# A change to a kernel

A Trainium2 kernel in raw Bass. Each change is traced through the code before it is run; then its result is given, and at the end why.

## The inputs

From the reference program:

~~~python
kernel_name = 'mk_adj_resnorm_d4_adj_128_167b89'
~~~

The reference program's inputs, by name, type and shape:

~~~text
x: float32 [64, 256, 128]
adj: float32 [256, 256]
L0_gnn_q: float32 [128, 128]
L0_gnn_k: float32 [128, 128]
L0_gnn_v: float32 [128, 128]
L1_gnn_w3_w: float32 [128, 256]
L1_gnn_w3_b: float32 [128]
L1_gnn_u3_w: float32 [128, 128]
L1_gnn_u3_b: float32 [128]
L1_gnn_w4_w: float32 [128, 256]
L1_gnn_w4_b: float32 [128]
L1_gnn_w5_w: float32 [128, 256]
L1_gnn_w5_b: float32 [128]
L1_gnn_u5_w: float32 [128, 128]
L1_gnn_u5_b: float32 [128]
L2_gnn_weight_1: float32 [128, 128, 7]
L3_gnn_psi_w: float32 [128, 128]
L3_gnn_psi_b: float32 [128]
L3_gnn_phi1_w: float32 [256, 128]
L3_gnn_phi1_b: float32 [128]
L3_gnn_phi2_w: float32 [128, 128]
L3_gnn_phi2_b: float32 [128]
~~~

## The kernel

This version passes the check below. Parts that the changes do not touch are left out, as marked.

~~~python
from contextlib import ExitStack
import concourse.bass as bass
from concourse import mybir
ALU = mybir.AluOpType
ACT = mybir.ActivationFunctionType
F32 = mybir.dt.float32
F32R = mybir.dt.float32r
EPS = 1e-5
def wait_count(eng, sem, count):
    if not isinstance(count, int) or count > 0:
        eng.wait_ge(sem, count)
def weave(first, second, behind):
    at = None
    for s in first:
        if at is None and s >= behind[0]:
            at = next(second)
        while at is not None and at < len(behind) and behind[at] <= s:
            at = next(second)
        yield s
    yield from second
def adj_resnorm_d4_kernel(nc, t, out):
    BATCHES, N, D = t["x"].shape
    assert D == 128 and N == 256
    KC = N // 128
    GB = 2
    TILES = GB * KC
    COLS = GB * N
    GROUPS = BATCHES // GB
    STEPS = 5
    SCORE = 1.0 / (8.0 * float(D) ** 0.5)
    x_view = t["x"].rearrange("b (c p) d -> p (b c) d", p=128)
    out_view = out.rearrange("b (c p) d -> p (b c) d", p=128)
    with ExitStack() as top:
        def keep(name, shape, dt=F32):
            return top.enter_context(nc.sbuf_tensor(name, shape, dt))
        psum = top.enter_context(nc.psum_tensor("psum", [128, 8, 512], F32))
        x1_dram = nc.dram_tensor("x1_dram", [GROUPS, 128, COLS], F32, kind="Internal").ap()
        h_dram = nc.dram_tensor("h_dram", [GROUPS, 128, COLS], F32, kind="Internal").ap()
# ... lines 39 to 71 left out
                def _(sp):
                    both = weave(attention["sync"](sp), gated["sync"](sp), [31])
                    for _ in weave(both, conv["sync"](sp), [150, 150, 159, 162]):
                        pass
                @block.gpsimd
                def _(pool):
                    both = weave(attention["gpsimd"](pool), gated["gpsimd"](pool), [31, 32, 33, 34])
                    for _ in weave(both, conv["gpsimd"](pool), [155, 159, 162]):
                        pass
                @block.tensor
                def _(pe):
                    both = weave(attention["tensor"](pe), gated["tensor"](pe), [31, 32, 33, 34])
                    for _ in weave(both, conv["tensor"](pe), [154, 158, 162]):
                        pass
                @block.scalar
                def _(act):
                    both = weave(attention["scalar"](act), gated["scalar"](act), [31, 32, 33, 34])
                    for _ in weave(both, conv["scalar"](act), [154, 156, 158, 160, 162]):
                        pass
                @block.vector
                def _(dve):
                    both = weave(attention["vector"](dve), gated["vector"](dve), [31.5, 32.5, 33.5, 34.5])
                    for _ in weave(both, conv["vector"](dve), [154, 158, 162]):
                        pass
def combine_stats(dve, stats, moments, parts, var_eps, parts_done, terms_done, var_done, n):
    D = 128
    dve.tensor_tensor(moments[:, :, :], stats[:, :, 0:3], stats[:, :, 3:6], ALU.add)
    dve.tensor_tensor(parts[:, 0, :], stats[:, :, 1], stats[:, :, 4], ALU.subtract).then_inc(parts_done, 1)
    dve.wait_ge(parts_done, n + 1)
    dve.tensor_scalar(parts[:, 1, :], moments[:, :, 2], 1.0 / D, EPS, ALU.mult, ALU.add)
    dve.scalar_tensor_tensor(out=parts[:, 2, :], in0=parts[:, 0, :], scalar=0.25, in1=parts[:, 0, :],
                             op0=ALU.mult, op1=ALU.mult)
    dve.tensor_scalar(moments[:, :, 1], moments[:, :, 1], -0.5, None, ALU.mult).then_inc(terms_done, 1)
    dve.wait_ge(terms_done, n + 1)
    dve.tensor_tensor(var_eps, parts[:, 1, :], parts[:, 2, :], ALU.add).then_inc(var_done, 1)
def attention_layer(nc, t, psum, env, ctx):
    KC, N, D, GB, TILES, COLS, GROUPS = (env[k] for k in ("KC", "N", "D", "GB", "TILES", "COLS", "GROUPS"))
# ... lines 109 to 112 left out
    wg_hi, wg_lo, ug_hi, ug_lo, psi_row = (env[k] for k in ("wg_hi", "wg_lo", "ug_hi", "ug_lo", "psi_row"))
    wc_hi, wc_lo, phi1m_hi, phi1m_lo, phi1x_hi, phi1x_lo = (
        env[k] for k in ("wc_hi", "wc_lo", "phi1m_hi", "phi1m_lo", "phi1x_hi", "phi1x_lo"))
    U, R = 8, 4
    LAG_S, LAG_MASK, LAG_OUT, LAG_COMBINE, LAG_NORM, LAG_STORE = 1, 2, 3, 4, 5, 6
    PEELED = 1
    def sb(name, shape, dt=F32):
        return ctx.enter_context(nc.sbuf_tensor(name, shape, dt))
    def sem(name):
        return ctx.enter_context(nc.semaphore(name))
    x_in = sb("x_in", [128, U, TILES, D])
    x_t = sb("x_t", [128, 2, COLS])
    xt_hi = sb("xt_hi", [128, 2, COLS], F32R)
    xt_lo = sb("xt_lo", [128, 2, COLS], F32R)
    p_hi = sb("p_hi", [128, 2, COLS], F32R)
    p_lo = sb("p_lo", [128, 2, COLS], F32R)
    qk_hi = sb("qk_hi", [128, D], F32R)
    qk_lo = sb("qk_lo", [128, D], F32R)
    shift = sb("shift", [128, 2, TILES])
    HALF = TILES // 2
    xv = sb("xv", [128, R, TILES, 132])
    cap = sb("cap", [128, 2 * COLS])
    e = sb("e", [128, R, TILES, N])
    y = sb("y", [128, R, TILES, D])
    x1 = sb("x1", [128, 2, TILES, D])
    den = sb("den", [128, 2, TILES])
    stats = sb("stats", [128, 2, TILES, 6])
    mv = sb("mv", [128, 2, TILES, 2])
    negmean = sb("negmean", [128, 2, TILES])
    rstd = sb("rstd", [128, 2, TILES])
    var_eps = sb("var_eps", [128, 2, TILES])
    minus_half = sb("minus_half", [128, TILES])
    half_set, var_done = sem("half_set"), sem("var_done")
    idle = sb("idle", [128, COLS], mybir.dt.bfloat16)
    idle_set = sem("idle_set")
    q_in, k_in = sb("q_in", [128, D]), sb("k_in", [128, D])
    qk_t = sb("qk_t", [128, 2, D])
    w_in = sb("w_in", [128, 3, 2 * D])
    u_in = sb("u_in", [128, 2, D])
    w_sum = sb("w_sum", [128, 3, D])
    w_dif = sb("w_dif", [128, D])
    conv_in = sb("conv_in", [128, D * 7])
    wcat = sb("wcat", [128, 4, D])
    phi1m = sb("phi1m", [128, D])
    phi1x = sb("phi1x", [128, D])
    row_in = sb("row_in", [128, 1, D])
    row_hi = sb("row_hi", [128, 1, D], F32R)
    B_XT, B_P, B_XV, B_S, B_O = 0, 1, 3, 4, 6
    x_loaded = [sem(f"x_loaded{i}") for i in range(U)]
    x1_out = [sem(f"x1_out{i}") for i in range(2)]
    ones_set = sem("ones_set")
    xt_mm, p_mm, xv_mm, s_mm, o_mm = (sem(n) for n in ("xt_mm", "p_mm", "xv_mm", "s_mm", "o_mm"))
    xt_done, xt_hi_done, xt_lo_done, p_hi_done, p_lo_done, xv_done, cap_done, exp_done = (
        sem(n) for n in ("xt_done", "xt_hi_done", "xt_lo_done", "p_hi_done", "p_lo_done", "xv_done", "cap_done", "exp_done"))
    shift_done, x1_half_done, qk_hi_done = sem("shift_done"), sem("x1_half_done"), sem("qk_hi_done")
    e_done, den_done, y_done, stats_done, mv_done, rstd_done, x1_done = (
        sem(n) for n in ("e_done", "den_done", "y_done", "stats_done", "mv_done", "rstd_done", "x1_done"))
    qk_loaded, v_loaded, adj_loaded, w_loaded, conv_loaded, rows_loaded, rest_loaded = (
        sem(n) for n in ("qk_loaded", "v_loaded", "adj_loaded", "w_loaded", "conv_loaded", "rows_loaded", "rest_loaded"))
    ident_zero, ident_done, rows_clear = sem("ident_zero"), sem("ident_done"), sem("rows_clear")
    qk_turned, qk_t_done, qk_mm, qk_done, adj_turned, adj_t_done = (
        sem(n) for n in ("qk_turned", "qk_t_done", "qk_mm", "qk_done", "adj_turned", "adj_t_done"))
    phi1m_loaded, wcat_done, wc_hi_done = sem("phi1m_loaded"), sem("wcat_done"), sem("wc_hi_done")
    w_summed, w_ready, w_turned, w_hi_done, row_hi_done, row_lo_done = (
        sem(n) for n in ("w_summed", "w_ready", "w_turned", "w_hi_done", "row_hi_done", "row_lo_done"))
    B_QKT, B_QK, B_ADJ, B_U, B_W = 4, 5, 6, 7, 2
    def run(eng, slot, lags, between=None, second=None):
        for s in range(PEELED * U):
            slot(s // U, s % U)
            if second is not None:
                second(s // U, s % U)
            if between is not None:
                between(s)
        with eng.Fori(PEELED, GROUPS // U - 1) as it:
            for u in range(U):
                slot(it, u)
                if second is not None:
                    second(it, u)
        for s in range(GROUPS - U, GROUPS + lags):
            slot(s // U, s % U)
            if second is not None:
                yield s - 0.5
                second(s // U, s % U)
            yield s
    def live(it, u, lag):
        return not isinstance(it, int) or 0 <= it * U + u - lag < GROUPS
    def sync(sp):
        def slot(it, u):
# ... lines 201 to 204 left out
            if live(it, u, LAG_STORE):
# ... lines 206 to 208 left out
                sp.dma_start(x1_dram[bass.ds(n, 1), :, :].rearrange("o p c -> (o p) c"),
                             x1[:, q, :, :].rearrange("p i d -> p (i d)")).then_inc(x1_out[q], 16)
            if isinstance(it, int) and s == 0:
                sp.dma_start(adj_n[:, :, :], t["adj"].rearrange("(c p) m -> p c m", p=128)).then_inc(adj_loaded, 16)
# ... lines 213 to 216 left out
                    sp.dma_start(u_in[:, i, :], t[name]).then_inc(w_loaded, 16)
                for i, name in enumerate(("L1_gnn_w4_b", "L1_gnn_w3_b", "L1_gnn_w5_b", "L1_gnn_u3_b", "L1_gnn_u5_b")):
                    sp.dma_start(bias_cols[:, i:i + 1], t[name].rearrange("(p o) -> p o", o=1)).then_inc(w_loaded, 16)
            if isinstance(it, int) and s == 3:
                sp.dma_start(conv_in[:, :], t["L2_gnn_weight_1"].rearrange("i o k -> i (o k)")).then_inc(conv_loaded, 16)
                sp.wait_ge(rows_clear, 1)
                for row in (0, 32):
                    sp.dma_start(row_in[row:row + 1, 0, :], t["L3_gnn_psi_b"].rearrange("(o d) -> o d", o=1))\
                      .then_inc(rows_loaded, 16)
                sp.dma_start(env["psi"][:, :], t["L3_gnn_psi_w"]).then_inc(rest_loaded, 16)
                sp.dma_start(phi1m[:, :], t["L3_gnn_phi1_w"][0:D, :]).then_inc(phi1m_loaded, 16)
                sp.dma_start(env["phi2_b"][:, :], t["L3_gnn_phi2_b"].rearrange("(o d) -> o d", o=1).broadcast_to([128, D]))\
                  .then_inc(rest_loaded, 16)
                sp.dma_start(phi1x[:, :], t["L3_gnn_phi1_w"][D:2 * D, :]).then_inc(phi1m_loaded, 16)
                sp.dma_start(env["phi2"][:, :], t["L3_gnn_phi2_w"]).then_inc(rest_loaded, 16)
                sp.dma_start(bias_cols[:, 5:6], t["L3_gnn_phi1_b"].rearrange("(p o) -> p o", o=1)).then_inc(rest_loaded, 16)
        yield from run(sp, slot, LAG_STORE)
        sp.wait_ge(rest_loaded, 16 * 4)
        for q in range(2):
            sp.wait_ge(x1_out[q], 16 * GROUPS // 2)
    def gpsimd(pool):
        pool.memset(ident[:, :], 0.0).then_inc(ident_zero, 1)
        pool.wait_ge(ident_zero, 1)
        pool.affine_select(out=ident[:, :], in_=ident[:, :], compare_op=ALU.not_equal, fill=1.0, base=0,
                           pattern=[[-1, 128]], channel_multiplier=1).then_inc(ident_done, 1)
        pool.memset(row_in[:, :, :], 0.0).then_inc(rows_clear, 1)
        pool.memset(xv[:, :, :, D:D + 1], 1.0).then_inc(ones_set, 1)
        pool.memset(minus_half[:, :], -0.5).then_inc(half_set, 1)
        pool.memset(ones[:, :].bitcast(F32), 1.0)
        pool.wait_ge(half_set, 1)
        def prepare(s):
            if s == 0:
                pool.wait_ge(w_loaded, 16 * 10)
                for i, src in enumerate((1, 2, 0)):
                    op = pool.tensor_tensor(w_sum[:, i, :], w_in[:, src, 0:D], w_in[:, src, D:2 * D], ALU.add)
                op.then_inc(w_summed, 1)
                pool.wait_ge(w_summed, 1)
                pool.tensor_tensor(w_dif[:, :], w_sum[:, 2, :], w_sum[:, 0, :], ALU.subtract).then_inc(w_ready, 1)
                pool.tensor_tensor(bias_cols[:, 6:8], bias_cols[:, 0:2], bias_cols[:, 3:4].broadcast_to([128, 2]), ALU.add)
                pool.tensor_tensor(bias_cols[:, 8:9], bias_cols[:, 2:3], bias_cols[:, 4:5], ALU.add)
            if s == 1:
                pool.wait_ge(adj_loaded, 16)
                pool.tensor_tensor(adj_sq_hi[:, :, :], adj_n[:, :, :], adj_n[:, :, :], ALU.mult)
            if s == 2:
                pool.wait_ge(conv_loaded, 16)
                by_power = conv_in[:, :].rearrange("p (o k) -> p k o", k=7)
                pool.tensor_copy(wcat[:, 3, :], by_power[:, 0, :])
                for j in range(1, 4):
                    op = pool.tensor_tensor(wcat[:, 3 - j, :], by_power[:, j, :], by_power[:, j + 3, :], ALU.add)
                op.then_inc(wcat_done, 1)
            if s == 3:
                pool.wait_ge(wcat_done, 1)
                pool.tensor_copy(wc_hi[:, :, :], wcat[:, :, :]).then_inc(wc_hi_done, 1)
                pool.wait_ge(phi1m_loaded, 32)
                pool.tensor_copy(phi1m_hi[:, :], phi1m[:, :]).then_inc(wc_hi_done, 1)
                pool.tensor_copy(phi1x_hi[:, :], phi1x[:, :]).then_inc(wc_hi_done, 1)
                pool.wait_ge(rows_loaded, 32)
                pool.tensor_copy(row_hi[:, :, :], row_in[:, :, :]).then_inc(row_hi_done, 1)
            if s == 4:
                pool.wait_ge(wc_hi_done, 3)
                pool.tensor_tensor(wc_lo[:, :, :], wcat[:, :, :], wc_hi[:, :, :].bitcast(F32), ALU.subtract)
            if s == 5:
                pool.tensor_tensor(phi1m_lo[:, :], phi1m[:, :], phi1m_hi[:, :].bitcast(F32), ALU.subtract)
                pool.tensor_tensor(phi1x_lo[:, :], phi1x[:, :], phi1x_hi[:, :].bitcast(F32), ALU.subtract)
            if s == 6:
                wide = [128, TILES, D]
                pool.wait_ge(row_hi_done, 1)
                pool.tensor_tensor(psi_row[:, :, :], row_in[:, :, :].broadcast_to(wide),
                                   row_hi[:, :, :].bitcast(F32).broadcast_to(wide), ALU.subtract).then_inc(row_lo_done, 1)
                pool.wait_ge(row_lo_done, 1)
                pool.tensor_copy(psi_row[0:1, :, :], row_hi[0:1, :, :].bitcast(F32).broadcast_to([1, TILES, D]))
        def slot(it, u):
            s = it * U + u
            if live(it, u, 0):
                pool.wait_ge(xt_done, s + 1)
                wait_count(pool, s_mm, s - 1)
            if live(it, u, LAG_NORM):
                n, q = s - LAG_NORM, (u - LAG_NORM) % 2
                pool.wait_ge(rstd_done, n + 1)
                wait_count(pool, x1_half_done, n - 1)
                pool.tensor_tensor(shift[:, q, :], negmean[:, q, :], rstd[:, q, :], ALU.mult).then_inc(shift_done, 1)
            if live(it, u, 0):
                pool.tensor_copy(xt_hi[:, u % 2, :], x_t[:, u % 2, :]).then_inc(xt_hi_done, 1)
            if live(it, u, LAG_MASK):
                n, r = s - LAG_MASK, (u - LAG_MASK) % R
                pool.wait_ge(exp_done, n + 1)
                if isinstance(it, int) and n == 0:
                    pool.wait_ge(adj_t_done, 1)
                eb = e[:, r, :, :].rearrange("p (b k) n -> p b (k n)", b=GB)
                mask = adj_t[:, :, :].rearrange("p (o k) n -> p o (k n)", o=1).broadcast_to([128, GB, KC * N])
                pool.tensor_tensor(eb, eb, mask, ALU.mult).then_inc(e_done, 1)
            if live(it, u, LAG_COMBINE):
                n, q = s - LAG_COMBINE, (u - LAG_COMBINE) % 2
                pool.wait_ge(var_done, n + 1)
                wait_count(pool, x1_done, n - 1)
                wait_count(pool, x1_half_done, n - 1)
                pool.tensor_tensor(rstd[:, q, :], var_eps[:, q, :], minus_half[:, :], ALU.pow).then_inc(rstd_done, 1)
        yield from run(pool, slot, LAG_NORM, prepare)
    def tensor(pe):
        def slot(it, u):
            s = it * U + u
            if live(it, u, 0):
                pe.wait_ge(x_loaded[u], (it + 1) * 16)
                wait_count(pe, xt_lo_done, s)
                for i in range(TILES):
                    mm = pe.transpose(psum[:, B_XT, i * 128:(i + 1) * 128], x_in[:, u, i, :], ident[:, :])
                mm.then_inc(xt_mm, 1)
            if live(it, u, LAG_OUT):
                n, r = s - LAG_OUT, (u - LAG_OUT) % R
                pe.wait_ge(e_done, n + 1)
                pe.wait_ge(xv_done, n + 1)
                if isinstance(it, int) and n == 0:
                    pe.wait_ge(ones_set, 1)
                wait_count(pe, y_done, n)
                for b in range(GB):
                    for c in range(KC):
                        for k in range(KC):
                            mm = pe.matmul(psum[:, B_O + b, c * N:c * N + D + 1],
                                           e[:, r, b * KC + k, c * 128:(c + 1) * 128],
                                           xv[:, r, b * KC + k, 0:D + 1], start=(k == 0), stop=(k == KC - 1))
                mm.then_inc(o_mm, 1)
            if live(it, u, LAG_S):
                n, q = s - LAG_S, (u - LAG_S) % 2
                pe.wait_ge(p_lo_done, n + 1)
                wait_count(pe, cap_done, n)
                for b in range(GB):
                    for k in range(KC):
                        i = b * KC + k
                        dst = psum[:, B_S + b, k * N:(k + 1) * N]
                        tile, cols = slice(i * 128, (i + 1) * 128), slice(b * N, (b + 1) * N)
                        pe.matmul(dst, xt_hi[:, q, tile], p_hi[:, q, cols], start=True, stop=False)
                        pe.matmul(dst, xt_lo[:, q, tile], p_hi[:, q, cols], start=False, stop=False)
                        mm = pe.matmul(dst, xt_hi[:, q, tile], p_lo[:, q, cols], start=False, stop=True)
                mm.then_inc(s_mm, 1)
            if live(it, u, 0):
                pe.wait_ge(xt_done, s + 1)
# ... lines 353 to 358 left out
                mm.then_inc(xv_mm, 1)
                pe.wait_ge(xt_lo_done, s + 1)
                if isinstance(it, int) and s == 0:
                    pe.wait_ge(qk_done, 1)
                pe.matmul(psum[:, B_P, :], qk_hi[:, :], xt_hi[:, u % 2, :], start=True, stop=False)
                pe.matmul(psum[:, B_P, :], qk_lo[:, :], xt_hi[:, u % 2, :], start=False, stop=False)
                pe.matmul(psum[:, B_P, :], qk_hi[:, :], xt_lo[:, u % 2, :], start=False, stop=True).then_inc(p_mm, 1)
        def weights(s):
            if s != 1:
                return
            pe.wait_ge(w_ready, 1)
            for i in range(2):
                pe.transpose(psum[:, B_U, i * D:(i + 1) * D], u_in[:, i, :], ident[:, :])
            for i, w in enumerate((w_sum[:, 0, :], w_sum[:, 1, :], w_dif[:, :])):
                mm = pe.transpose(psum[:, B_W, i * D:(i + 1) * D], w, ident[:, :])
            mm.then_inc(w_turned, 1)
# ... lines 375 to 390 left out
    def scalar(act):
        def slot(it, u):
            s = it * U + u
            if live(it, u, LAG_S):
                n, q = s - LAG_S, (u - LAG_S) % 2
                act.wait_ge(p_mm, n + 1)
                wait_count(act, s_mm, n - 1)
                act.copy(p_hi[:, q, :], psum[:, B_P, :]).then_inc(p_hi_done, 1)
            if live(it, u, 0):
                act.wait_ge(xt_mm, s + 1)
                wait_count(act, xv_mm, s - 1)
                act.copy(x_t[:, u % 2, :], psum[:, B_XT, :]).then_inc(xt_done, 1)
            if live(it, u, LAG_MASK):
                n, r = s - LAG_MASK, (u - LAG_MASK) % R
                act.wait_ge(cap_done, n + 1)
                wait_count(act, o_mm, n - R + 1)
                act.activation(e[:, r, :, :].rearrange("p i n -> p (i n)"), cap[:, :], ACT.Exp,
                               scale=8.0).then_inc(exp_done, 1)
            if live(it, u, LAG_NORM):
                n, q = s - LAG_NORM, (u - LAG_NORM) % 2
                act.wait_ge(shift_done, n + 1)
                if not isinstance(it, int):
                    act.wait_ge(x1_out[q], it * (16 * U // 2) + 16 * ((u - LAG_NORM) // 2))
                elif n >= 2:
                    act.wait_ge(x1_out[q], 16 * (n // 2))
                for i in range(HALF, TILES):
                    op = act.activation(x1[:, q, i, :], y[:, (u - LAG_NORM) % R, i, :], ACT.Identity,
                                        bias=shift[:, q, i:i + 1], scale=rstd[:, q, i:i + 1])
                op.then_inc(x1_half_done, 1)
            if live(it, u, LAG_S):
                n = s - LAG_S
                act.wait_ge(s_mm, n + 1)
                wait_count(act, exp_done, n)
                act.activation(cap[:, :], psum[:, B_S:B_S + GB, :].rearrange("p b n -> p (b n)"), ACT.Tanh,
                               scale=SCORE).then_inc(cap_done, 1)
            if live(it, u, 0):
                act.wait_ge(xv_mm, s + 1)
                wait_count(act, o_mm, s - R + 1)
                act.copy(xv[:, u % R, :, 0:D], psum[:, B_XV, :].rearrange("p (i d) -> p i d", d=D)).then_inc(xv_done, 1)
        act.dma_start(q_in[:, :], t["L0_gnn_q"]).then_inc(qk_loaded, 16)
        act.dma_start(k_in[:, :], t["L0_gnn_k"]).then_inc(qk_loaded, 16)
        act.dma_start(v[:, :], t["L0_gnn_v"]).then_inc(v_loaded, 16)
        yield from run(act, slot, LAG_NORM)
    def vector(dve):
        def slot(it, u):
            s = it * U + u
            if live(it, u, LAG_COMBINE):
                dve.wait_ge(stats_done, s - LAG_COMBINE + 1)
                wait_count(dve, shift_done, s - LAG_COMBINE - 1)
                wait_count(dve, x1_done, s - LAG_COMBINE - 1)
            if live(it, u, LAG_S):
                n, q = s - LAG_S, (u - LAG_S) % 2
                dve.wait_ge(p_hi_done, n + 1)
                wait_count(dve, s_mm, n - 1)
                dve.tensor_tensor(p_lo[:, q, :], psum[:, B_P, :], p_hi[:, q, :].bitcast(F32),
                                  ALU.subtract).then_inc(p_lo_done, 1)
            if live(it, u, LAG_COMBINE):
                n, q = s - LAG_COMBINE, (u - LAG_COMBINE) % 2
                for i in range(TILES):
                    op = dve.bn_aggr(mv[:, q, i, 0:2], stats[:, q, i, :])
                op.then_inc(mv_done, 1)
                dve.wait_ge(mv_done, n + 1)
                dve.tensor_scalar(var_eps[:, q, :], mv[:, q, :, 1], EPS, None, ALU.add)
                dve.tensor_scalar(negmean[:, q, :], mv[:, q, :, 0], -1.0, None, ALU.mult).then_inc(var_done, 1)
            if live(it, u, LAG_OUT):
                n, r, q = s - LAG_OUT, (u - LAG_OUT) % R, (u - LAG_OUT) % 2
                dve.wait_ge(o_mm, n + 1)
                sums = psum[:, B_O:B_O + GB, :].rearrange("p b (c n) -> p (b c) n", c=KC)
                wait_count(dve, x1_half_done, n - 3)
                dve.reciprocal(den[:, q, :], sums[:, :, D]).then_inc(den_done, 1)
                dve.wait_ge(den_done, n + 1)
                for i in range(TILES):
                    op = dve.scalar_tensor_tensor(out=y[:, r, i, :], in0=sums[:, i, 0:D], scalar=den[:, q, i:i + 1],
                                                  in1=x_in[:, (u - LAG_OUT) % U, i, :], op0=ALU.mult, op1=ALU.add)
                op.then_inc(y_done, 1)
            if live(it, u, 0):
                dve.wait_ge(xt_hi_done, s + 1)
                wait_count(dve, s_mm, s - 1)
                dve.tensor_tensor(xt_lo[:, u % 2, :], psum[:, B_XT, :], xt_hi[:, u % 2, :].bitcast(F32),
                                  ALU.subtract).then_inc(xt_lo_done, 1)
            if live(it, u, LAG_OUT):
                dve.wait_ge(y_done, n + 1)
                for i in range(TILES):
                    op = dve.bn_stats(stats[:, q, i, :], y[:, r, i, :])
                op.then_inc(stats_done, 1)
        def normalise(it, u):
            s = it * U + u
            if live(it, u, LAG_NORM):
                n, q = s - LAG_NORM, (u - LAG_NORM) % 2
                dve.wait_ge(rstd_done, n + 1)
                if not isinstance(it, int):
                    dve.wait_ge(x1_out[q], it * (16 * U // 2) + 16 * ((u - LAG_NORM) // 2))
                elif n >= 2:
                    dve.wait_ge(x1_out[q], 16 * (n // 2))
                for i in range(HALF):
                    op = dve.tensor_scalar(x1[:, q, i, :], y[:, (u - LAG_NORM) % R, i, :], negmean[:, q, i:i + 1], rstd[:, q, i:i + 1],
                                           ALU.add, ALU.mult)
                op.then_inc(x1_done, 1)
        dve.memset(idle[:, :], 0.0).then_inc(idle_set, 1)
        dve.wait_ge(qk_turned, 1)
        dve.tensor_copy(qk_t[:, :, :], psum[:, B_QKT, 0:2 * D].rearrange("p (k n) -> p k n", k=2)).then_inc(qk_t_done, 1)
        dve.wait_ge(qk_mm, 1)
        dve.tensor_copy(qk_hi[:, :], psum[:, B_QK, 0:D]).then_inc(qk_hi_done, 1)
        dve.wait_ge(qk_hi_done, 1)
        dve.tensor_tensor(qk_lo[:, :], psum[:, B_QK, 0:D], qk_hi[:, :].bitcast(F32), ALU.subtract).then_inc(qk_done, 1)
        dve.wait_ge(adj_turned, 1)
        dve.tensor_copy(adj_t[:, :, :], psum[:, B_ADJ, :].rearrange("p (k n) -> p k n", k=KC)).then_inc(adj_t_done, 1)
        dve.tensor_copy(adj_t_hi[:, :, :], psum[:, B_ADJ, :].rearrange("p (k n) -> p k n", k=KC))
        def weights(s):
            if s != 1:
                return
            dve.wait_ge(w_turned, 1)
            dve.tensor_copy(ug_hi[:, :, :], psum[:, B_U, 0:2 * D].rearrange("p (k n) -> p k n", k=2)).then_inc(w_hi_done, 1)
            dve.tensor_copy(wg_hi[:, :, :], psum[:, B_W, 0:3 * D].rearrange("p (k n) -> p k n", k=3)).then_inc(w_hi_done, 1)
            dve.wait_ge(w_hi_done, 2)
            dve.tensor_tensor(ug_lo[:, :, :], psum[:, B_U, 0:2 * D].rearrange("p (k n) -> p k n", k=2),
                              ug_hi[:, :, :].bitcast(F32), ALU.subtract)
            dve.tensor_tensor(wg_lo[:, :, :], psum[:, B_W, 0:3 * D].rearrange("p (k n) -> p k n", k=3),
                              wg_hi[:, :, :].bitcast(F32), ALU.subtract)
        dve.wait_ge(adj_t_done, 1)
        yield from run(dve, slot, LAG_NORM, weights, second=normalise)
    programs = {"sync": sync, "gpsimd": gpsimd, "tensor": tensor, "scalar": scalar, "vector": vector}
    return programs, {"x1_out": x1_out, "xt_done": xt_lo_done, "pt_done": p_lo_done, "xv_done": xv_done,
                      "cap_done": cap_done, "att_y_done": y_done}
def gated_layer(nc, psum, env, ctx):
    KC, N, D, GB, TILES, COLS, GROUPS, STEPS = (env[k] for k in ("KC", "N", "D", "GB", "TILES", "COLS", "GROUPS", "STEPS"))
# ... lines 517 to 520 left out
    B_R_COL, B_Z, B_C = bias[:, 6:7], bias[:, 7:8], bias[:, 8:9]
    G = 8
    SETS = GROUPS // G
    SET_SLOTS = STEPS * G
    SLOTS = SETS * SET_SLOTS
    def sb(name, shape, dt=F32):
        return ctx.enter_context(nc.sbuf_tensor(name, shape, dt))
    def sem(name):
        return ctx.enter_context(nc.semaphore(name))
    x1 = sb("g_x1", [128, G, TILES, D])
    h = sb("h", [128, G, COLS])
    h_hi = sb("h_hi", [128, 2, COLS], F32R)
# ... lines 533 to 541 left out
    B_HN, B_M, B_R, B_GATE = 0, 1, 2, 4
    B_CAND = (3, 6)
# ... lines 544 to 547 left out
        sem(n) for n in ("hn_hi_done", "hn_lo_done", "m_hi_done", "m_lo_done", "r_done", "z_done", "c_done"))
    h_hi_done, h_lo_done, rh_hi_done, rh_lo_done = (
        sem(n) for n in ("h_hi_done", "h_lo_done", "rh_hi_done", "rh_lo_done"))
    rh_done, dif_done, inc_done, h_done = (sem(n) for n in ("rh_done", "dif_done", "inc_done", "h_done"))
    def run(eng, slot, lags):
        for g in range(G):
            yield g
            slot(0, g, 0)
        with eng.Fori(G, SET_SLOTS, G) as base:
            for g in range(G):
                slot(base, g, None)
        with eng.Fori(1, SETS - 1) as k:
            for g in range(G):
                slot(k * SET_SLOTS, g, k)
            with eng.Fori(G, SET_SLOTS, G) as step:
                for g in range(G):
                    slot(k * SET_SLOTS + step, g, None)
        last = (SETS - 1) * SET_SLOTS
        for g in range(G):
            slot(last, g, SETS - 1)
        with eng.Fori(last + G, SLOTS - G, G) as base:
            for g in range(G):
                slot(base, g, None)
        for s in range(SLOTS - G, SLOTS + lags):
            slot(s // G * G, s % G, None)
            yield s
    def live(base, g, lag):
        return not isinstance(base, int) or 0 <= base + g - lag < SLOTS
    earlier = {}
    def sync(sp):
        def load(g, k):
            sp.dma_start(x1[:, g, :, :].rearrange("p i d -> p (i d)"),
                         x1_dram[bass.ds(k * G + g, 1), :, :].rearrange("o p c -> (o p) c")).then_inc(x1_loaded[g], 16)
        def store(g, k):
            sp.wait_ge(h_done, k * SET_SLOTS + (SET_SLOTS - G + g + 1))
            sp.dma_start(h_dram[bass.ds(k * G + g, 1), :, :].rearrange("o p c -> (o p) c"), h[:, g, :])\
              .then_inc(h_out[g], 16)
# ... lines 585 to 604 left out
    def gpsimd(pool):
        def slot(base, g, k):
# ... lines 607 to 610 left out
            if live(base, g, 3):
# ... lines 612 to 614 left out
                pool.tensor_tensor(rh_lo[:, q, :], rh[:, q, :], rh_hi[:, q, :].bitcast(F32),
                                   ALU.subtract).then_inc(rh_lo_done, 1)
            if live(base, g, 1):
                q = (g - 1) % 2
                pool.tensor_copy(h_hi[:, q, :], h[:, (g - 1) % G, :]).then_inc(h_hi_done, 1)
                pool.wait_ge(h_hi_done, s)
                pool.tensor_tensor(h_lo[:, q, :], h[:, (g - 1) % G, :], h_hi[:, q, :].bitcast(F32),
                                   ALU.subtract).then_inc(h_lo_done, 1)
        yield from run(pool, slot, 3)
    def tensor(pe):
        def slot(base, g, k):
            s = base + g
            if live(base, g, 0):
                if k is not None:
                    pe.wait_ge(x1_loaded[g], k * 16 + 16)
                else:
# ... lines 631 to 634 left out
                for i in range(TILES):
                    src = x1[:, g, i, :] if k is not None else h[:, g, i * 128:(i + 1) * 128]
                    mm = pe.transpose(psum[:, B_HN, i * 128:(i + 1) * 128], src, ident[:, :])
                mm.then_inc(hn_mm, 1)
# ... lines 639 to 691 left out
    def scalar(act):
        def slot(base, g, k):
            s = base + g
            if live(base, g, 0):
                act.wait_ge(hn_mm, s + 1)
                wait_count(act, m_mm, s - 1)
                if k is not None:
                    if not (isinstance(k, int) and k == 0):
                        act.wait_ge(h_out[g], k * 16)
                    act.copy(h[:, g, :], psum[:, B_HN, :])
                    act.copy(hn_hi[:, g % 2, :, :], x1[:, g, :, :]).then_inc(hn_hi_done, 1)
                else:
                    act.copy(hn_hi[:, g % 2, :, :].rearrange("p i d -> p (i d)"), psum[:, B_HN, :]).then_inc(hn_hi_done, 1)
# ... lines 705 to 726 left out
    def vector(dve):
        def slot(base, g, k):
            s = base + g
            hg, cb = h[:, (g - 4) % G, :], psum[:, B_CAND[(g - 4) % 2], :]
            if live(base, g, 4):
                dve.wait_ge(c_done, s - 3)
                dve.tensor_tensor(cb, cb, hg, ALU.subtract).then_inc(dif_done, 1)
            if live(base, g, 0):
                dve.wait_ge(hn_hi_done, s + 1)
                src = x1[:, g, :, :].rearrange("p i d -> p (i d)") if k is not None else psum[:, B_HN, :]
                dve.tensor_tensor(hn_lo[:, g % 2, :, :].rearrange("p i d -> p (i d)"), src,
                                  hn_hi[:, g % 2, :, :].rearrange("p i d -> p (i d)").bitcast(F32),
                                  ALU.subtract).then_inc(hn_lo_done, 1)
            if live(base, g, 4):
                dve.wait_ge(dif_done, s - 3)
                dve.wait_ge(z_done, s - 3)
                dve.tensor_tensor(cb, cb, z[:, (g - 4) % 2, :], ALU.mult).then_inc(inc_done, 1)
            if live(base, g, 1):
                dve.wait_ge(m_hi_done, s)
                dve.tensor_tensor(m_lo[:, (g - 1) % 4, :], psum[:, B_M, :], m_hi[:, (g - 1) % 4, :].bitcast(F32),
                                  ALU.subtract).then_inc(m_lo_done, 1)
            if live(base, g, 2):
                q = (g - 2) % 2
                dve.wait_ge(r_done, s - 1)
                wait_count(dve, rh_lo_done, s - 3)
                dve.tensor_tensor(rh[:, q, :], psum[:, B_R, :], h[:, (g - 2) % G, :],
                                  ALU.mult).then_inc(rh_done, 1)
            if live(base, g, 4):
                dve.wait_ge(inc_done, s - 3)
                dve.tensor_tensor(hg, cb, hg, ALU.add).then_inc(h_done, 1)
        yield from run(dve, slot, 4)
    programs = {"sync": sync, "gpsimd": gpsimd, "tensor": tensor, "scalar": scalar, "vector": vector}
# ... lines 759 to 761 left out
def graph_conv_layers(nc, psum, env, ctx, earlier):
    KC, N, D, GB, TILES, COLS, GROUPS = (env[k] for k in ("KC", "N", "D", "GB", "TILES", "COLS", "GROUPS"))
# ... lines 764 to 769 left out
    U = 4
    PEELED = 2
    L_T2, L_W, L_X3, L_F, L_Y3, L_RES = 1, 2, 3, 4, 5, 6
    LN0, LN2, LN1 = 0, 1, 2
    BATCH = 3 * TILES
    def sb(name, shape, dt=F32):
        return ctx.enter_context(nc.sbuf_tensor(name, shape, dt))
    def sem(name):
        return ctx.enter_context(nc.semaphore(name))
    ht = sb("ht", [128, 2, COLS])
    x1 = sb("c_x1", [128, 2, TILES, D])
    y1 = sb("c_y1", [128, 2, TILES, D])
    x2 = sb("x2", [128, 4, TILES, D])
# ... lines 783 to 801 left out
    moments = sb("c_moments", [128, 2, BATCH, 3])
    negmean = sb("c_negmean", [128, 2, BATCH])
    parts = sb("c_parts", [128, 3, BATCH])
    var_eps = sb("c_var_eps", [128, 2, BATCH])
    rstd = sb("c_rstd", [128, 2, BATCH])
    shift = sb("c_shift", [128, 2, BATCH])
    minus_half = sb("c_minus_half", [128, BATCH])
    B_C = (0, 4)
    B_T1, B_T23, B_F, B_M = 7, 2, 3, 6
    GATED = earlier["slots"]
# ... lines 812 to 815 left out
    y1_mm, x2t_mm, x3t_mm, f_mm, msg_mm, hid_mm, o_mm = (
        sem("c_" + n) for n in ("y1_mm", "x2t_mm", "x3t_mm", "f_mm", "msg_mm", "hid_mm", "o_mm"))
# ... lines 818 to 826 left out
    bn_done = [sem(f"c_bn_done{i}") for i in range(3)]
    parts_done, terms_done, var_done, rstd_done, rstd_x3_done, shift_done = (
        sem("c_" + n) for n in ("parts_done", "terms_done", "var_done", "rstd_done", "rstd_x3_done", "shift_done"))
    def run(eng, slot, lags, second=None):
        for s in range(PEELED * U):
            yield s if second is None else 2 * s
            slot(s // U, s % U)
            if second is not None:
                yield 2 * s + 1
                second(s // U, s % U)
        with eng.Fori(PEELED, GROUPS // U) as it:
            for u in range(U):
                slot(it, u)
                if second is not None:
                    second(it, u)
        for u in range(lags):
            slot(GROUPS // U + u // U, u % U)
    def live(it, u, lag):
        return not isinstance(it, int) or 0 <= it * U + u - lag < GROUPS
    def upto(count):
        return min(count, GROUPS) if isinstance(count, int) else count
    def flat(ap):
        return ap.rearrange("p i d -> p (i d)")
    def tile(b, c):
        return c * GB + b
    def cols(i):
        return slice(i * 128, (i + 1) * 128)
    def x2t_bank(it, n):
        return B_T1 if isinstance(it, int) and n == 0 else B_T23
    def power(j):
        pair, half = (3 - j) // 2, (3 - j) % 2
        return psum[:, B_C[pair]:B_C[pair] + 2, half * 256:half * 256 + 256]
    def by_block(ap):
        return ap.rearrange("p (c b) d -> p c (b d)", c=KC)
# ... lines 861 to 881 left out
    def gpsimd(pool):
        pool.memset(minus_half[:, :], -0.5).then_inc(half_set, 1)
        pool.wait_ge(half_set, 1)
        def slot(it, u):
            s, p = it * U + u, u % 2
            if live(it, u, L_F):
# ... lines 888 to 892 left out
                pool.tensor_tensor(x3b[:, (u - L_F) % 2, :, :], x3[:, (u - L_F) % 4, :, :],
                                   phi2_b[:, :].rearrange("p (o d) -> p o d", o=1).broadcast_to([128, TILES, D]),
                                   ALU.add).then_inc(x3b_done, 1)
                pool.tensor_copy(x3t_hi[:, :], x3t[:, :]).then_inc(x3t_hi_done, 1)
                pool.wait_ge(x3t_hi_done, n + 1)
                pool.tensor_tensor(x3t_lo[:, :], x3t[:, :], x3t_hi[:, :].bitcast(F32), ALU.subtract).then_inc(x3t_lo_done, 1)
            pool.wait_ge(var_done, s + 1)
            if live(it, u, L_X3):
                early = slice(LN1 * TILES, BATCH)
# ... lines 902 to 904 left out
            if late.start < late.stop:
                pool.tensor_tensor(rstd[:, p, late], var_eps[:, p, late], minus_half[:, late], ALU.pow).then_inc(rstd_done, 1)
                pool.wait_ge(rstd_done, s + 1)
                pool.tensor_tensor(shift[:, p, late], negmean[:, p, late], rstd[:, p, late], ALU.mult).then_inc(shift_done, 1)
        yield from run(pool, slot, L_Y3)
    def tensor(pe):
        def weights(q, pair, c):
            for which, w in ((x2t_hi, wc_hi), (x2t_hi, wc_lo), (x2t_lo, wc_hi)):
                for b in range(GB):
                    dst = psum[:, B_C[pair] + c, :].rearrange("p (j b d) -> p j b d", j=2, b=GB)[:, :, b, :]
                    mm = pe.matmul(dst, which[:, q, cols(tile(b, c))], w[:, 2 * pair:2 * pair + 2, :],
                                   start=(b == 0 and which is x2t_hi and w is wc_hi), stop=(which is x2t_lo),
                                   skip_group_check=True)
            return mm
        def spread(n, level):
            pe.wait_ge(c_lo_done[level], n + 1)
            for c in range(KC):
                dst = power(2 - level)[:, c, :]
                for k in range(KC):
                    lhs = adj_hi[:, k, c * 128:(c + 1) * 128]
                    pe.matmul(dst, lhs, flat(c_hi[:, level, k * GB:(k + 1) * GB, :]), start=False, stop=False,
                              skip_group_check=True)
                    mm = pe.matmul(dst, lhs, flat(c_lo[:, level, k * GB:(k + 1) * GB, :]), start=False,
                                   stop=(k == KC - 1), skip_group_check=True)
            mm.then_inc(a_mm[level], 1)
# ... lines 930 to 1019 left out
    def scalar(act):
        def inner_hi(n, level, ready):
            act.wait_ge(ready, n + 1)
            wait_count(act, a_mm[level], n)
            act.copy(by_block(c_hi[:, level, :, :]), power(3 - level)).then_inc(c_hi_done[level], 1)
        def slot(it, u):
# ... lines 1026 to 1037 left out
            if live(it, u, L_RES):
                n, p, q = s - L_RES, (u - 1) % 2, u % 2
                act.wait_ge(shift_done, n + L_Y3 + 1)
                if not isinstance(it, int) or n >= 2:
                    act.wait_ge(res_out[q], it * (16 * U // 2) + 16 * ((u - L_RES) // 2))
# ... lines 1043 to 1066 left out
        def normalise_x2(it, u):
            s = it * U + u
            if live(it, u, 0):
                p = u % 2
                act.wait_ge(shift_done, s + 1)
                wait_count(act, y2_done, s - 3)
                for i in range(TILES):
                    j = LN0 * TILES + i
                    op = act.activation(x2[:, u % 4, i, :], y1[:, u % 2, i, :], ACT.Identity,
                                        bias=shift[:, p, j:j + 1], scale=rstd[:, p, j:j + 1])
                op.then_inc(x2_done, 1)
        yield from run(act, slot, L_RES, normalise_x2)
    def vector(dve):
        dve.memset(stats[:, :, :], 0.0).then_inc(stats_clear, 1)
        dve.wait_ge(stats_clear, 1)
        def inner_lo(n, level):
            dve.wait_ge(c_hi_done[level], n + 1)
            dve.tensor_tensor(by_block(c_lo[:, level, :, :]), power(3 - level),
                              by_block(c_hi[:, level, :, :]).bitcast(F32), ALU.subtract).then_inc(c_lo_done[level], 1)
        def moments_of(which, src):
            for i in range(TILES):
                op = dve.bn_stats(stats[:, which * TILES + i, :], src(i))
            op.then_inc(bn_done[which], 1)
        def slot(it, u):
            s, p = it * U + u, u % 2
            w, m = s - L_W, s - L_F
            if live(it, u, L_Y3):
# ... lines 1094 to 1097 left out
                dve.tensor_tensor(flat(y3[:, q, :, :]), psum[:, B_M, :], flat(x3b[:, q, :, :]),
                                  ALU.add).then_inc(y3_done, 1)
                dve.wait_ge(y3_done, n + 1)
                moments_of(LN2, lambda i: y3[:, q, i, :])
            if live(it, u, L_W):
                inner_lo(w, 0)
            if live(it, u, L_F):
                dve.wait_ge(f_hi_done, m + 1)
                dve.scalar_tensor_tensor(out=flat(f_lo[:, :, :]), in0=psum[:, B_F, :], scalar=0.0,
                                         in1=flat(f_hi[:, :, :]).bitcast(F32), op0=ALU.max,
                                         op1=ALU.subtract).then_inc(f_lo_done, 1)
            if live(it, u, 0):
                dve.wait_ge(y1_mm, s + 1)
                wait_count(dve, x2_done, s - 1)
                dve.tensor_tensor(y1[:, u % 2, :, :].rearrange("p (c b) d -> p c b d", c=KC),
                                  psum[:, B_T1, :].rearrange("p (c b d) -> p c b d", c=KC, b=GB),
                                  x1[:, u % 2, :, :].rearrange("p (b c) d -> p c b d", b=GB),
                                  ALU.add).then_inc(y1_done, 1)
                dve.wait_ge(y1_done, s + 1)
                moments_of(LN0, lambda i: y1[:, u % 2, i, :])
# ... lines 1118 to 1123 left out
            dve.tensor_tensor(moments[:, p, :, :], stats[:, :, 0:3], stats[:, :, 3:6], ALU.add)
            dve.tensor_tensor(parts[:, 0, :], stats[:, :, 1], stats[:, :, 4], ALU.subtract).then_inc(parts_done, 1)
            dve.wait_ge(parts_done, s + 1)
            dve.tensor_scalar(parts[:, 1, :], moments[:, p, :, 2], 1.0 / D, EPS, ALU.mult, ALU.add)
            dve.scalar_tensor_tensor(out=parts[:, 2, :], in0=parts[:, 0, :], scalar=0.25, in1=parts[:, 0, :],
                                     op0=ALU.mult, op1=ALU.mult)
            dve.tensor_scalar(negmean[:, p, :], moments[:, p, :, 1], -0.5, None, ALU.mult).then_inc(terms_done, 1)
            dve.wait_ge(terms_done, s + 1)
            dve.tensor_tensor(var_eps[:, p, :], parts[:, 1, :], parts[:, 2, :], ALU.add).then_inc(var_done, 1)
            if live(it, u, L_F):
                dve.wait_ge(msg_hi_done, m + 1)
                dve.tensor_tensor(msg_lo[:, :], psum[:, B_M, :], msg_hi[:, :].bitcast(F32),
                                  ALU.subtract).then_inc(msg_lo_done, 1)
            if live(it, u, L_W):
                inner_lo(w, 2)
# ... lines 1139 to 1146 left out
            if live(it, u, L_T2):
# ... lines 1148 to 1150 left out
                dve.tensor_tensor(x2t_lo[:, q, :], psum[:, x2t_bank(it, n), :], x2t_hi[:, q, :].bitcast(F32),
                                  ALU.subtract).then_inc(x2t_lo_done, 1)
            if live(it, u, L_W):
                dve.wait_ge(a_mm[2], w + 1)
                wait_count(dve, x3_done, w)
                dve.tensor_tensor(by_block(y2[:, :, :]), power(0), by_block(x2[:, (u - L_W) % 4, :, :]),
                                  ALU.add).then_inc(y2_done, 1)
                dve.wait_ge(y2_done, w + 1)
                moments_of(LN1, lambda i: y2[:, i, :])
        yield from run(dve, slot, L_Y3)
    return {"sync": sync, "gpsimd": gpsimd, "tensor": tensor, "scalar": scalar, "vector": vector}
_INS = ["x", "adj", "L0_gnn_q", "L0_gnn_k", "L0_gnn_v", "L1_gnn_w3_w", "L1_gnn_w3_b", "L1_gnn_u3_w", "L1_gnn_u3_b",
        "L1_gnn_w4_w", "L1_gnn_w4_b", "L1_gnn_w5_w", "L1_gnn_w5_b", "L1_gnn_u5_w", "L1_gnn_u5_b", "L2_gnn_weight_1",
        "L3_gnn_psi_w", "L3_gnn_psi_b", "L3_gnn_phi1_w", "L3_gnn_phi1_b", "L3_gnn_phi2_w", "L3_gnn_phi2_b"]
def kernel(**inputs):
# ... lines 1166 to 1171 left out
    for name in _INS:
        a = _np.ascontiguousarray(inputs[name])
        arrays[f"in_{name}_dram"] = a
        args[name] = nc.dram_tensor(f"in_{name}_dram", a.shape, _mybir.dt.from_np(a.dtype), kind="ExternalInput").ap()
    shape = inputs["x"].shape
    out = nc.dram_tensor("out_dram", shape, _mybir.dt.float32, kind="ExternalOutput").ap()
# ... lines 1178 to 1181 left out
~~~

## The check

Each version is built for the chip and then run in the instruction-level simulator with its race detector on. The run must end, and the outputs must be finite and agree with the reference within bounds. A version can fail by a data race, a semaphore race, a deadlock, NaN or inf, wrong values, a read of memory that it has not written, or a refusal by the build. The simulator fills memory that was never written with NaN and refuses most reads of bytes that still belong to an earlier tile.

## Change 1, to the kernel above

~~~diff
--- before.py
+++ after.py
@@ -137,7 +137,7 @@
     x1 = sb("x1", [128, 2, TILES, D])
     den = sb("den", [128, 2, TILES])
     stats = sb("stats", [128, 2, TILES, 6])
-    mv = sb("mv", [128, 2, TILES, 2])
+    mv = psum[:, 7, D + 16:D + 16 + 4 * TILES].rearrange("p (q i k) -> p q i k", q=2, k=2)
     negmean = sb("negmean", [128, 2, TILES])
     rstd = sb("rstd", [128, 2, TILES])
     var_eps = sb("var_eps", [128, 2, TILES])
@@ -452,6 +452,11 @@
                 dve.wait_ge(mv_done, n + 1)
                 dve.tensor_scalar(var_eps[:, q, :], mv[:, q, :, 1], EPS, None, ALU.add)
                 dve.tensor_scalar(negmean[:, q, :], mv[:, q, :, 0], -1.0, None, ALU.mult).then_inc(var_done, 1)
+            if live(it, u, 0):
+                dve.wait_ge(xt_hi_done, s + 1)
+                wait_count(dve, s_mm, s - 1)
+                dve.tensor_tensor(xt_lo[:, u % 2, :], psum[:, B_XT, :], xt_hi[:, u % 2, :].bitcast(F32),
+                                  ALU.subtract).then_inc(xt_lo_done, 1)
             if live(it, u, LAG_OUT):
                 n, r, q = s - LAG_OUT, (u - LAG_OUT) % R, (u - LAG_OUT) % 2
                 dve.wait_ge(o_mm, n + 1)
@@ -463,11 +468,6 @@
                     op = dve.scalar_tensor_tensor(out=y[:, r, i, :], in0=sums[:, i, 0:D], scalar=den[:, q, i:i + 1],
                                                   in1=x_in[:, (u - LAG_OUT) % U, i, :], op0=ALU.mult, op1=ALU.add)
                 op.then_inc(y_done, 1)
-            if live(it, u, 0):
-                dve.wait_ge(xt_hi_done, s + 1)
-                wait_count(dve, s_mm, s - 1)
-                dve.tensor_tensor(xt_lo[:, u % 2, :], psum[:, B_XT, :], xt_hi[:, u % 2, :].bitcast(F32),
-                                  ALU.subtract).then_inc(xt_lo_done, 1)
             if live(it, u, LAG_OUT):
                 dve.wait_ge(y_done, n + 1)
                 for i in range(TILES):
~~~

### Trace

1. The diff, hunk by hunk.
 - Hunk 1: `mv` stops being an SBUF tensor and becomes a view of `psum[:, 7, 144:160]`, F32, rearranged to [128, q=2, i=4, k=2].
 - Hunk 2: adds the `xt_lo` block (waits `xt_hi_done`, `s_mm`; reads bank 0; increments `xt_lo_done`) after the combine block, before the wait on `o_mm`.
 - Hunk 3: removes the same block from its place after `y_done`'s increment. Its two waits move with it.

2. Shape and legality of the view. D = 128 and TILES = 2*2 = 4, so 144 to 144+16 = 160, and 16 = 2*4*2. That is 64 bytes, inside the 512-word bank. VectorE may write 4-byte types to PSUM, and `mv` is F32. The readers are `tensor_scalar(var_eps..., mv[:, q, :, 1], ...)` and the `negmean` one, each with one PSUM tensor input. Both follow `dve.wait_ge(mv_done, n + 1)`, after `bn_aggr` wrote all four tiles. Legal and written before read.

3. Do the bytes of bank 7 collide with another user's? `B_O = 6`, so b = 1 writes bank 7 at `c * N:c * N + D + 1`: columns 0..128 and 256..384. Columns 144..159 are free there. In the printed lines `B_U = 7` uses 0..255, but its setup reads happen after slot 1, while the first `bn_aggr` is in slot 4 on the same VectorE queue, after `dve.wait_ge(w_turned, 1)` and after the wait for `stats_done >= 1` from slot 3, which covers those reads. A `start=True` matmul clears only written-bits and leaves data. No byte is shared with live output data.

4. Does the moved `xt_lo` deadlock? At s = 10 it needs `xt_hi_done >= 11` and `s_mm >= 9`. Pool's copy 10 needs `xt_done >= 11`, from ScalarE's copy after `xt_mm >= 11`. TensorE's transposes 10 need `xt_lo_done >= 10`, from VectorE slot 9. Pool's `shift` before that copy needs `rstd_done >= 5`, from Pool slot 9 at the latest, fed by `var_done >= 5` of VectorE slot 9. `s_mm >= 9` is TensorE slot 9, whose output matmuls need `y_done >= 6`, from VectorE slot 8. None needs y of slot 10. At s = 0 the block waits only on `xt_hi_done >= 1`; in the tail (s >= GROUPS) it is absent. No cycle in the printed lines.

5. Does the early `xt_lo` overwrite something? `xt_lo[:, 0]` at s = 10 was last read by scores n = 8; `s_mm >= 9` covers them. The later `bn_stats` block uses n, r, q set by its own LAG_OUT block, and the moved block assigns none of them. The `x_in` reload waits in `sync` are left out (lines 201 to 204), so whether they relied on `xt_lo` following y cannot be settled.

6. Bank 7 now has VectorE accesses outside the `o_mm`/`y_done` handshake. The Trainium skill's PSUM page says two engines must not touch one bank and quadrant together even at disjoint columns, and the hardware does not arbitrate. Is `bn_aggr` ordered against the output matmuls?
 Take s = 10. TensorE runs output n = 7 after `pe.wait_ge(e_done, 8)`, `pe.wait_ge(xv_done, 8)`, `wait_count(pe, y_done, 7)`, and before it the transposes' `xt_lo_done >= 10`. `y_done = 7` is y of n = 6, VectorE slot 9; `xt_lo_done = 10` is also slot 9. Nothing there includes VectorE slot 10.
 VectorE slot 10 writes `mv` for n = 6 after `stats_done >= 7`, `shift_done >= 5`, `x1_done >= 5`, `p_hi_done >= 10`, `s_mm >= 8`. `p_hi_done = 10` comes from `p_mm = 10`, the end of TensorE slot 9. Output n = 7 is issued in slot 10, after that. The wait that would cover it, `dve.wait_ge(o_mm, n + 1)` = 8, stands after `bn_aggr`, `var_eps` and `negmean`.

7. Checking the reverse direction through other engines: `e_done = 8` is Pool's mask n = 7, in Pool slot 9. `xv_done = 8` is ScalarE slot 7. Neither waits for VectorE's slot 10. So the matmuls into bank 7 and the `mv` write and reads are unordered both ways.

8. Other trips. First: s = 4, VectorE `mv` for n = 0 against outputs n = 1, which need `y_done >= 1`, VectorE slot 3; same gap. Last: at s = GROUPS + 2 the outputs n = GROUPS - 1 meet `mv` for n = GROUPS - 2. At s = GROUPS + 3 no outputs remain and `o_mm` has already covered them. The moved block does not touch bank 7 and adds no wait on `o_mm`.

9. Weighing. Shape, data, written-bits and progress hold. The `mv` accesses in bank 7, all four quadrants, stand beside the TensorE output writes with no semaphore path in either direction, from slot 4 on in nearly every slot. The values might survive, since the columns are disjoint, but the order is missing on every schedule. The forecast is a PSUM bank conflict reported as a data race.

Verdict before the run: it fails with a data race (chance of passing: 6 in 100).

### Result

The version failed with a data race.

~~~text
PsumBankConflict: PSUM bank conflict (core 0): DVE WRITE(psum) and the earlier PE WRITE(psum) both use PSUM bank 7, partitions 0-31, and nothing orders them: the earlier instruction is PE instruction #121 and engine DVE is only synchronized with PE instructions through #109.
Prior Instruction I-1940 :  PE Matmult out=[dt.float32@psum_set+3840:[[4096, 128], [1, 129]]] in=[dt.float32@xv_set+924:[[2112, 128], [1, 129]], dt.float32@e_set+1920:[[4096, 128], [1, 128]]] start_tensor_calc=False stop_tensor_calc=True tile_size=(128, 128) tile_position=(0, 0)  update:S[o_mm]++1
Current Instruction I-8405 : DVE BNStatsAggregate out=[dt.float32@psum_set+3728:[[4096, 128], [1, 2]]] in=[dt.float32@stats_set:[[48, 128], [1, 6]]] 
~~~

## Trying a fix

Steps 6 and 8 found it: the DVE write at 3728 is `mv` of n = 0; PE #121, at 3840, ends outputs n = 1, while DVE is synchronized only through #109. `bn_aggr` needs `o_mm >= n + 2` first; `xt_lo` moves above it, keeping its lead over that wait.

~~~diff
--- before.py
+++ after.py
@@ -445,6 +445,13 @@
                 dve.tensor_tensor(p_lo[:, q, :], psum[:, B_P, :], p_hi[:, q, :].bitcast(F32),
                                   ALU.subtract).then_inc(p_lo_done, 1)
+            if live(it, u, 0):
+                dve.wait_ge(xt_hi_done, s + 1)
+                wait_count(dve, s_mm, s - 1)
+                dve.tensor_tensor(xt_lo[:, u % 2, :], psum[:, B_XT, :], xt_hi[:, u % 2, :].bitcast(F32),
+                                  ALU.subtract).then_inc(xt_lo_done, 1)
             if live(it, u, LAG_COMBINE):
                 n, q = s - LAG_COMBINE, (u - LAG_COMBINE) % 2
+                if live(it, u, LAG_OUT):
+                    dve.wait_ge(o_mm, n + 2)
                 for i in range(TILES):
                     op = dve.bn_aggr(mv[:, q, i, 0:2], stats[:, q, i, :])
@@ -453,9 +460,4 @@
                 dve.tensor_scalar(var_eps[:, q, :], mv[:, q, :, 1], EPS, None, ALU.add)
                 dve.tensor_scalar(negmean[:, q, :], mv[:, q, :, 0], -1.0, None, ALU.mult).then_inc(var_done, 1)
-            if live(it, u, 0):
-                dve.wait_ge(xt_hi_done, s + 1)
-                wait_count(dve, s_mm, s - 1)
-                dve.tensor_tensor(xt_lo[:, u % 2, :], psum[:, B_XT, :], xt_hi[:, u % 2, :].bitcast(F32),
-                                  ALU.subtract).then_inc(xt_lo_done, 1)
             if live(it, u, LAG_OUT):
                 n, r, q = s - LAG_OUT, (u - LAG_OUT) % R, (u - LAG_OUT) % 2
~~~

Outputs s - 3 finish before `mv` is written; outputs s - 2 wait for `y_done` from y of s - 3, which follows the `mv` reads on VectorE. The `live` test avoids waiting for an output beyond GROUPS. Outputs s - 3 need nothing from VectorE slot s, so no cycle is expected. The remaining risks are the unprinted `x_in` reload and a later bank 7 user that the first fault hid. Passing is likely. Chance of passing: 86 in 100.

The patched version passed the check.

The run confirms that the bank conflict is gone and that no deadlock or further race appeared in the simulator; the patched version was not run on a chip. The patch cures the fault and keeps both parts of the change. It gives up the overlap of the combine step with the output matmuls of the next group, and `xt_lo` now precedes that step too. Keeping `mv` in SBUF would save the overlap but drop that part.

## Why change 1 failed

The deciding rule, in the Trainium skill's PSUM page, is that two engines' accesses need order per bank and quadrant, not per byte. Before the change `mv` was in SBUF, so the combine step touched no PSUM and could run beside the output matmuls. VectorE's reads of their banks stood behind `dve.wait_ge(o_mm, n + 1)`, and `y_done` held the next matmuls back.

On a chip, overlapping accesses raise `PSUM_COLLISION` even at disjoint columns, and a colliding VectorE write is mostly dropped, so a chip is exposed to harm; not run there.

The trace in hindsight. The forecast was right, by the right cause. Steps 6 and 8 decided it. Step 4 has a false count: "needs `rstd_done >= 5`" and "fed by `var_done >= 5`". With `LAG_NORM` = 5, slot 10 has n = 5 and waits for `rstd_done >= 6`, fed by `var_done >= 6`. The slots it names, Pool 9 and VectorE 9, are right, so its finding of no cycle stands. Step 5 left the `x_in` reload open because those `sync` lines are left out. The patched version passed with `xt_lo` ahead of y, so the check found no fault in that order, though the lines themselves stay unseen.

To carry over. When a small VectorE buffer is moved into spare columns of a PSUM bank that matmuls write, check each of its accesses for a wait that covers those matmuls and for one that holds the next ones back, by bank and quadrant rather than by column.
